# A change to a kernel

A Trainium2 kernel in raw Bass. Each change is traced through the code before it is run; then its result is given, and at the end why.

## The inputs

From the reference program:

~~~python
kernel_name = 'mk_adaln_d1_jaxref_r8_616be5'
~~~

The reference program's inputs, by name, type and shape:

~~~text
L0_attn_x: float32 [8, 512, 128]
L0_attn_Wq: float32 [128, 128]
L0_attn_Wk: float32 [128, 128]
L0_attn_Wv: float32 [128, 128]
L0_attn_Wo: float32 [128, 128]
L0_ffn_Wqkv: float32 [6, 128, 3072]
L0_ffn_q_scale: float32 [6, 64]
L0_ffn_k_scale: float32 [6, 64]
L0_ffn_Wo: float32 [6, 1024, 128]
L0_ffn_ln_g: float32 [6, 128]
L0_ffn_ln_b: float32 [6, 128]
L0_ffn_W1: float32 [6, 128, 682]
L0_ffn_b1: float32 [6, 682]
L0_ffn_W2: float32 [6, 341, 128]
L0_ffn_b2: float32 [6, 128]
L0_c: float32 [8, 128]
L0_wmod: float32 [128, 768]
~~~

## The kernel

This version passes the check below. Parts that the changes do not touch are left out, as marked.

~~~python
import concourse.bass as bass
from concourse import mybir
from contextlib import ExitStack
import numpy as np
BATCH, TOKENS, DIM = 8, 512, 128
P = 128
TILES = TOKENS // P
A_HEADS = 16
A_HDIM = DIM // A_HEADS
DEPTH, HEADS, HDIM, WINDOW = 6, 16, 64, 32
INNER = HEADS * HDIM
FF = int(DIM * 4 * 2 / 3)
PAIRS = HEADS // 2
# ... lines 14 to 20 left out
def constants():
# ... lines 22 to 30 left out
    for g in range(4):
        for hh in range(4):
            for e in range(4):
                for d in range(A_HDIM):
                    src, dst = A_HDIM * (4 * g + hh) + d, 32 * hh + A_HDIM * e + d
# ... lines 36 to 39 left out
    half = np.arange(0, HDIM, 2, dtype=f)
# ... lines 41 to 46 left out
    rope = np.zeros((2, TOKENS, 2, HDIM), f)
# ... lines 48 to 58 left out
class Tally:
# ... lines 60 to 62 left out
        self.last = [e for e in self.steady if e.endswith("'")]
    def at(self, n, name):
        if isinstance(n, int) and n == 0:
            return self.first.index(name) + 1
        if isinstance(n, int) and n == NSEQ:
            return len(self.first) + (NSEQ - 1) * len(self.steady) + self.last.index(name) + 1
        return (n - 1) * len(self.steady) + len(self.first) + self.steady.index(name) + 1
# ... lines 70 to 73 left out
class AttnTally:
# ... lines 75 to 86 left out
    def at(self, b, name):
        return self.start(b) + self.events(b).index(name) + 1
# ... lines 89 to 111 left out
FILLS = fill_order()
BY_VECTOR = ("wo0'", "wo1'", "mean'", "var'", "spread'", "up3'", "up4'", "up5'")
FILL = Tally(FILLS)
# ... lines 115 to 118 left out
def program(nc, t_in, out):
    f32, f32r, bf16 = mybir.dt.float32, mybir.dt.float32r, mybir.dt.bfloat16
    ALU, ACT, AX = mybir.AluOpType, mybir.ActivationFunctionType, mybir.AxisListType
    def need(eng, sem, value):
        if not isinstance(value, int) or value > 0:
            eng.wait_ge(sem, value)
    ctx = ExitStack()
    with ctx:
# ... lines 127 to 130 left out
        sb, _, _ = alloc(ctx)
        resT = sb("resT", [P, BATCH, TOKENS])
        ident = sb("ident", [P, P])
# ... lines 134 to 143 left out
NEWTON = 3
RSQRT_STEPS = 1 + 3 * NEWTON
def rsqrt(nc, dve, x, y, t, sem, base):
    first_guess(nc, x, y, sem)
    for i in range(NEWTON):
        newton(nc, dve, x, y, t, sem, base, i)
    dve.wait_ge(sem, base + RSQRT_STEPS)
def first_guess(nc, x, y, sem):
    i32, ALU = mybir.dt.int32, mybir.AluOpType
    nc.vector.tensor_scalar(y.bitcast(i32), x.bitcast(i32), -0.5, float(0x5F3759DF), ALU.mult, ALU.add).then_inc(sem, 1)
def newton(nc, dve, x, y, t, sem, base, i):
    ALU = mybir.AluOpType
    dve.wait_ge(sem, base + 3 * i + 1)
    nc.vector.tensor_tensor(t, y, y, ALU.mult).then_inc(sem, 1)
    dve.wait_ge(sem, base + 3 * i + 2)
    nc.vector.scalar_tensor_tensor(t, t, -0.5, x, ALU.mult, ALU.mult).then_inc(sem, 1)
    dve.wait_ge(sem, base + 3 * i + 3)
    nc.vector.scalar_tensor_tensor(y, t, 1.5, y, ALU.add, ALU.mult).then_inc(sem, 1)
def part_a(nc, t_in, alloc, need, x_attended, resT, ident, masks, causal_mask, ident_bf, mod, vecs):
# ... lines 163 to 165 left out
    with ctx:
        sb, ps, sem = alloc(ctx)
# ... lines 168 to 176 left out
        rope = sb("rope", [P, 4, TOKENS])
# ... lines 178 to 247 left out
        def _(sp):
# ... lines 249 to 251 left out
            sp.dma_start(ident[:, :], t_in["ident"]).then_inc(loaded, 16)
# ... lines 253 to 258 left out
            sp.dma_start(rope[:, :, :], t_in["a_rope"]).then_inc(loaded, 16)
            sp.dma_start(sel_raw[:, :, :], t_in["a_sel"].rearrange("p g s f -> p (g s) f")).then_inc(loaded, 16)
            sp.dma_start(xtok[:, :, :], xv).then_inc(x_in, 16)
            with nc.sync.Fori(1, BATCH) as b:
                sp.wait_ge(g_dve, A_DVE.at(b, "yt'"))
                tiles = bass.ds((b - 1) * TILES, TILES)
                sp.dma_start(x_attended[:, tiles, :], xtok[:, tiles, :]).then_inc(kept, 16)
            sp.wait_ge(g_dve, A_DVE.at(BATCH, "yt'"))
            tiles = slice((BATCH - 1) * TILES, BATCH * TILES)
            sp.dma_start(x_attended[:, tiles, :], xtok[:, tiles, :]).then_inc(kept, 16)
# ... lines 269 to 273 left out
        def _(pe):
# ... lines 275 to 277 left out
            nc.tensor.transpose(sc[1][:, 0:BATCH], c_row[:, :], ident[0:BATCH, 0:BATCH]).then_inc(tr_w, 1)
# ... lines 279 to 297 left out
            def body(b, cur, prev, nxt):
                def fill(name, body):
# ... lines 300 to 322 left out
                def scores(i):
                    h, j = units[i]
                    g, hh = divmod(h, 4)
                    if j == 0 and hh == 0:
                        pe.wait_ge(g_act, A_ACT.at(b, "g7") if g == 3 else A_ACT.start(b))
# ... lines 328 to 330 left out
                    bank, width = sc[i % 3], (j + 1) * P
# ... lines 332 to 402 left out
        def _(act):
# ... lines 404 to 411 left out
            def body(b, cur, prev, nxt):
                def out(name, *args, **kw):
                    act.wait_ge(g_fill, A_FILL.at(b, name))
# ... lines 415 to 468 left out
        def _(pool):
            nc.gpsimd.memset(values[:, :, :, :], 0.0).then_inc(val_z, 1)
            with nc.gpsimd.Fori(0, BATCH) as b:
                for u in range(NQ):
# ... lines 473 to 475 left out
                    nc.gpsimd.tensor_tensor(pr, pr, rden[:, u % 2, :].rearrange("p (h o) -> p h o", o=1)
                                            .broadcast_to([P, 4, w]), ALU.mult).then_inc(scaled, 1)
        @block.vector
        def _(dve):
            nc.vector.memset(vecs[:, :, :], 0.0).then_inc(vec_z, 1)
            dve.wait_ge(ev_w, 1)
            for i in range(2):
                src = wT[:, i, :].rearrange("p (a two) -> p a two", two=2)
                dst = wT[:, 4 + i, :].rearrange("p (a two) -> p a two", two=2)
                nc.vector.tensor_scalar(dst[:, :, 0:1], src[:, :, 1:2], -1.0, None, ALU.mult).then_inc(rot_w, 1)
                nc.vector.tensor_copy(dst[:, :, 1:2], src[:, :, 0:1]).then_inc(rot_w, 1)
# ... lines 487 to 495 left out
            nc.vector.tensor_scalar(both, both, 1.0, None, ALU.add).then_inc(mod_d, 1)
            nc.vector.tensor_scalar(sgn[:, :, :], gates, 0.0, 2.0, ALU.is_ge, ALU.mult).then_inc(mod_d, 1)
            dve.wait_ge(mod_d, 2)
            nc.vector.tensor_scalar(sgn[:, :, :], sgn[:, :, :], -1.0, None, ALU.add).then_inc(mod_d, 1)
            dve.wait_ge(mod_d, 3)
            nc.vector.tensor_tensor(gates, gates, sgn[:, :, :], ALU.mult).then_inc(mod_d, 1)
            dve.wait_ge(mod_d, 4)
            nc.vector.scalar_tensor_tensor(gates, gates, 0.25, sgn[:, :, :], ALU.max, ALU.mult).then_inc(mod_d, 1)
            dve.wait_ge(mod_d, 5)
            dve.wait_ge(x_in, 16)
            def body(b, cur, prev, nxt):
                def norm(seq, ahead, part):
                    base = norms_before(b, ahead) * 9
                    root = norms_before(b, ahead) * RSQRT_STEPS
# ... lines 510 to 512 left out
                    if part == 1:
# ... lines 514 to 518 left out
                        nc.vector.tensor_scalar(var[:, :].rearrange("p (t o) -> p t o", o=1), mv[:, :, 1:2], 1e-5, None,
                                                ALU.add).then_inc(st, 1)
# ... lines 521 to 524 left out
                    if part == 2 + NEWTON:
                        dve.wait_ge(rstd_d, root + RSQRT_STEPS)
                        for j in range(TILES):
                            nc.vector.tensor_scalar(xn[:, j:j + 1, :], xtok[:, bass.ds(seq * TILES + j, 1), :], mv[:, j, 0:1],
                                                    rstd[:, j:j + 1], ALU.subtract, ALU.mult).then_inc(nrm, 1)
# ... lines 530 to 535 left out
                for i in range(NU + LAG + 1):
# ... lines 537 to 539 left out
                    if prev and i == 10:
                        dve.wait_ge(g_fill, A_FILL.at(b, "yt'"))
                        xb = xtok[:, bass.ds((b - 1) * TILES, TILES), :]
                        nc.vector.tensor_tensor(xb, gbank("yt'")[:, :].rearrange("p (t f) -> p t f", t=TILES), xb,
                                                ALU.add).then_inc(g_dve, 1)
# ... lines 545 to 548 left out
                    if nxt and i == 19:
                        if prev:
                            dve.wait_ge(g_fill, A_FILL.at(b, "h2'"))
# ... lines 552 to 555 left out
                    if nxt and 28 <= i < 32:
                        name, (c, r) = ("q", "qr", "k", "kr")[i - 28], divmod(i - 28, 2)
                        dve.wait_ge(g_fill, A_FILL.at(b, name))
                        nc.vector.tensor_tensor((rot1, rot2)[r][:, c, :], gbank(name)[:, :], rope[:, i - 28, :],
                                                ALU.mult).then_inc(g_dve, 1)
                        if r:
                            dve.wait_ge(*gfree(b, name))
                            nc.vector.tensor_tensor(rot1[:, c, :], rot1[:, c, :], rot2[:, c, :], ALU.add).then_inc(rope_a, 1)
# ... lines 564 to 582 left out
def part_b(nc, t_in, alloc, need, resT, ident, win_mask, ident_bf, vecs):
# ... lines 584 to 586 left out
    with ctx:
        sb, ps, sem = alloc(ctx)
# ... lines 589 to 595 left out
        rope0 = sb("rope0", [P, 2, TILES, 2, HDIM])
        rope = sb("rope_b", [P, 2, TILES, 2, HDIM])
        qks = sb("qks", [P, 2, HDIM])
        mean_w = sb("mean_w", [P, P])
        xa_hi = sb("xa_hi", [P, WINDOW + TOKENS], f32r)
# ... lines 601 to 610 stand in the diff
        prob = [sb(f"prob_b{i}", [P, PAIRS, 2, KEYS]) for i in range(2)]
        rmax = sb("rmax", [P, 2, PAIRS])
        rsum = sb("rsum", [P, PAIRS, 2])
        rinv = sb("rinv", [P, PAIRS, 2])
        pT = sb("pT", [P, PAIRS, P])
        vown = sb("vown", [P, 2, 2, PAIRS, HDIM])
        vmoved = sb("vmoved", [P, 3, PAIRS, HDIM])
        otok = sb("otok_b", [P, PAIRS, 2, HDIM])
        oT = sb("oT_b", [P, PAIRS, TOKENS])
        first_raw = oT[:, :, :].rearrange("p q t -> p (q t)")
        x1 = sb("x1", [P, TOKENS])
# ... lines 622 to 625 left out
        dev = hid[:, 1, :].rearrange("p (t f) -> p t f", t=TILES)
        proj = [ps(f"proj{c}", [P, INNER]) for c in range(2)]
# ... lines 628 to 631 left out
        zeroed = sem("zeroed")
        w_hi_done = sem("w_hi_done"); w_lo_done = sem("w_lo_done")
        x_hi_done = sem("x_hi_done"); x_lo_done = sem("x_lo_done")
        moved = sem("moved"); add_done = sem("add_done")
        pe_passed = sem("pe_passed"); sp_passed = sem("sp_passed")
# ... lines 637 to 643 stand in the diff
        prob_done = sem("prob_done")
        xs_done = sem("xs_done"); xq_done = sem("xq_done")
        h_done = sem("h_done")
        vec_done = sem("vec_done"); res_done = sem("res_done")
        block = ctx.enter_context(nc.Block())
        wqkv = t_in["L0_ffn_Wqkv"]
        half_tokens = TOKENS // 2
        stage = [[(slice(0, 64), WINDOW, 0, half_tokens), (slice(64, P), WINDOW + 1, 0, half_tokens - 1)],
                 [(slice(0, 64), WINDOW + half_tokens, half_tokens, half_tokens),
                  (slice(64, P), WINDOW + half_tokens, half_tokens - 1, half_tokens)]]
# ... lines 654 to 658 left out
        def free_before(n, name):
            kind = FILL.first if isinstance(n, int) and n == 0 else \
                FILL.last if isinstance(n, int) and n == NSEQ else FILL.steady
            i = kind.index(name)
            for k in range(i - 1, -1, -1):
                if bank_of(kind[k]) == bank_of(name):
                    e = kind[k]
                    return (dve_free, DVE_FREE.at(n, e)) if e in BY_VECTOR else (act_free, ACT_FREE.at(n, e))
            if kind is FILL.first:
# ... lines 668 to 670 left out
        def _(sp):
            sp.dma_start(rope0[:, :, :, :, :], t_in["b_rope"]).then_inc(consts_in, 16)
            def load_qks(layer):
                for c, name in enumerate(("L0_ffn_q_scale", "L0_ffn_k_scale")):
                    sp.dma_start(qks[:, c, :], t_in[name][layer, :].broadcast_to([P, HDIM])).then_inc(qks_in, 16)
            load_qks(bass.ds(0, 1))
            def load_wo(layer):
                src = t_in["L0_ffn_Wo"][layer, :, :]
                sp.dma_start(wo[:, 0, :, :], src.rearrange("l (c p) f -> p (l c) f", p=P)).then_inc(wo_in, 16)
                for s in range(2):
                    sp.dma_start(wo[64 * s:64 * s + 64, 1, :, :],
                                 src.rearrange("l (c s p) f -> s p (l c) f", s=2, p=64)[1 - s, :, :, :]).then_inc(wo_in, 16)
# ... lines 683 to 687 left out
            for s in range(BATCH):
                chunk = slice(s * WCHUNK, (s + 1) * WCHUNK)
                sp.dma_start(first_raw[:, chunk], wqkv[0, :, chunk]).then_inc(raw_in, 16)
            load_wo(bass.ds(0, 1))
            load_ffn(bass.ds(0, 1))
            def body(n, cur, prev):
                for j in range(TILES):
                    if cur and j == 0:
# ... lines 696 to 702 stand in the diff
                        if j == 1:
                            sp.wait_ge(fill, FILL.at(n, "wo1'"))
                            load_wo(layer)
                        if j == 3:
                            sp.wait_ge(fill, FILL.at(n, "down'"))
                            load_ffn(layer)
                    if cur:
                        sp.wait_ge(act_free, ACT_FREE.at(n, f"V{j}1"))
                        sp.sem_inc(sp_passed, 1)
                        if j or prev:
                            sp.wait_ge(fill, FILL.at(n, f"O{(j - 1) % TILES}1" + ("" if j else "'")))
                        own, before = vown[:, j % 2, :, :, :], vown[:, 1 - j % 2, :, :, :]
                        for dst, k, rows, src, b in ((64, 0, 64, own[0:64], 1), (0, 0, 64, own[64:P], 1),
# ... lines 716 to 718 left out
                            sp.dma_start(vmoved[dst:dst + rows, k, :, :], src[:, b, :, :]).then_inc(moved, 16)
            pipelined(sp, nc.sync, body)
        @block.tensor
        def _(pe):
            pe.wait_ge(zeroed, 6)
            def body(n, cur, prev):
                m = n - 1
                parity = (n // BATCH) % 2
                def begin(name):
                    need(pe, *free_before(n, name))
                    return ring[bank_of(name)]
                def split_product(bank, x_cols, w_cols):
                    nc.tensor.matmul(bank, xa_hi[:, x_cols], w_cols(w_hi), start=True, stop=False)
                    nc.tensor.matmul(bank, xa_hi[:, x_cols], w_cols(w_lo), start=False, stop=False)
                    return nc.tensor.matmul(bank, xa_lo[:, x_cols], w_cols(w_hi), start=False, stop=True)
                def project(j, q, c):
                    if j == 0 and c == 0:
                        pe.wait_ge(x_lo_done, 2 + q * 4)
                        pe.wait_ge(w_lo_done, BATCH + q)
                    if j == 2 and c == 0:
# ... lines 739 to 745 stand in the diff
                            return w[:, bass.ds(par, 1), off:off + 512]
                        last = split_product(proj[c][:, k * 512:(k + 1) * 512], xcols, cols)
                    last.then_inc(proj_full, 1)
                def values(t, b):
                    start = WINDOW + t * P
                    bank = begin(f"V{t}{b}")
                    def cols(w):
                        return w[:, bass.ds(parity, 1), 2 * INNER:3 * INNER].rearrange(
                            "p o (q h d) -> p (o q) h d", h=2, d=HDIM)[:, :, b, :]
                    split_product(bank[:, :], slice(start, start + P), cols).then_inc(fill, 1)
                def transpose_probs(t, mark):
                    pe.wait_ge(prob_done, (m if mark else n) * 4 + t + 1)
                    for i in range(2):
                        bank = begin(f"P{t}{i}{mark}")
                        for p in range(4):
                            last = nc.tensor.transpose(bank[:, p * P:(p + 1) * P], prob[t % 2][:, 4 * i + p, :, :].rearrange("p s k -> p (s k)"), ident[:, :])
                        last.then_inc(fill, 1)
                def weigh(t, mark):
                    pe.wait_ge(act_free, ACT_FREE.at(n, f"P{t}1{mark}"))
                    pe.wait_ge(moved, ((m if mark else n) * 4 + t + 1) * 7 * 16)
                    for s in range(2):
                        bank = begin(f"O{t}{s}{mark}")[:, :].rearrange("p (q k) -> p q k", q=PAIRS)
                        pe.sem_inc(pe_passed, 1)
                        for p in range(PAIRS):
                            for w in range(4):
# ... lines 771 to 773 left out
                                last = nc.tensor.matmul(
                                    bank[32 * w:32 * w + 32, p, :], pT[64 * s:64 * s + 64, p, 32 * w:32 * w + 32],
                                    v[64 * s:64 * s + 64, :], start=True, stop=True)
                        last.then_inc(fill, 1)
                def turn(t, mark):
                    pe.wait_ge(act_free, ACT_FREE.at(n, f"O{t}1{mark}"))
                    for i in range(2):
                        bank = begin(f"Q{t}{i}{mark}")
                        for p in range(4):
                            last = nc.tensor.transpose(bank[:, p * P:(p + 1) * P],
                                                       otok[:, 4 * i + p, :, :].rearrange("p s d -> p (s d)"), ident[:, :])
                        last.then_inc(fill, 1)
                def feed_down():
                    pe.wait_ge(w2_in, n * 32)
                    pe.wait_ge(dve_free, DVE_FREE.at(n, "up5'"))
                    bank = begin("down'")
                    for i, (o, w) in enumerate(FFC):
                        last = nc.tensor.matmul(bank[:, :], w2[0:w, i, :], hid[0:w, i, :], start=(i == 0), stop=(i == 2))
                    last.then_inc(fill, 1)
# ... lines 793 to 803 stand in the diff
                    if k == 0:
                        need(pe, sub_done, n * 4 + j)
                        for s in range(2):
                            mask = win_mask[j].rearrange("p (o k) -> p o k", o=1).broadcast_to([P, PAIRS, KEYS])
                            nc.tensor.matmul(scr[:, s, :, :], ident_bf, mask, start=True, stop=True)
                    else:
                        pe.sem_inc(pe_passed, 1)
                    for p in range(4 * k, 4 * k + 4):
                        for b in range(2):
                            for w in range(4):
                                s = b ^ (w // 2)
                                rows = slice(64 * b, 64 * b + 64)
# ... lines 816 to 824 left out
                def output(i):
                    pe.wait_ge(wo_in, n * 48)
                    pe.wait_ge(act_free, ACT_FREE.at(n, "Q31'"))
                    bank = begin(f"wo{i}'")
                    for p in range(PAIRS):
                        ot = oT[:, p, :].rearrange("p (t i k) -> p t i k", t=TILES, i=2)[:, :, i, :]
                        last = nc.tensor.matmul(bank[:, 0:TOKENS // 2], wo[:, i, p, :], ot, start=(p == 0),
                                                stop=(p == PAIRS - 1))
                    last.then_inc(fill, 1)
                def feed_up(pieces):
                    pe.wait_ge(w1_in, n * 16)
                    pe.wait_ge(h_done, m + 1)
                    for i in pieces:
                        o, w = FFC[i % 3]
                        o += FF if i < 3 else 0
                        bank = begin(f"up{i}'")
                        nc.tensor.matmul(bank[0:w, :], w1[:, o:o + w], xc[:, :], start=True, stop=True).then_inc(fill, 1)
                for j in range(TILES):
                    t, mark = (j - 1) % TILES, "'" if j == 0 else ""
                    on = prev if j == 0 else cur
                    ahead = (j + 1, n) if j < TILES - 1 else (0, n + 1)
                    if prev and j == 3:
                        feed_up((0, 1))
                    if cur:
                        project(*ahead, 0)
# ... lines 850 to 853 left out
                    if cur:
                        transpose_qk(j, 0)
                        if j == 1:
                            project(*ahead, 1)
                            transpose_qk(j, 1)
                        else:
                            transpose_qk(j, 1)
                            project(*ahead, 1)
# ... lines 862 to 870 left out
                    if prev and j == 2:
                        pe.wait_ge(xq_done, m + 1)
                        bank = begin("var'")
                        for i in range(TILES):
                            last = nc.tensor.matmul(bank[:, i:i + 1], xq[:, i * P:(i + 1) * P], mean_w[:, 0:1],
                                                    start=True, stop=True)
                        last.then_inc(fill, 1)
# ... lines 878 to 885 left out
                    if prev and j == 1:
                        pe.wait_ge(xs_done, n * 2)
                        bank = begin("mean'")
                        nc.tensor.matmul(bank[:, :], mean_w[:, :], xs[:, :], start=True, stop=True).then_inc(fill, 1)
                    if prev and j == 2:
                        pe.wait_ge(spread_done, m + 1)
                        bank = begin("spread'")
                        for i in range(TILES):
                            last = nc.tensor.transpose(bank[:, i * P:(i + 1) * P], dev[:, i, :], ident[:, :])
                        last.then_inc(fill, 1)
# ... lines 896 to 905 left out
        def _(act):
            act.wait_ge(zeroed, 6)
            def stage_hi(seq, half):
                for rows, col, tok, width in stage[half]:
# ... lines 910 to 915 left out
            for s in range(BATCH):
                chunk = slice(s * WCHUNK, (s + 1) * WCHUNK)
                split_hi(slice(0, 1), chunk, BATCH * 16, first_raw[:, chunk].rearrange("p (o f) -> p o f", o=1))
            stage_hi(slice(0, 1), 0)
            def body(n, cur, prev):
                m = n - 1
                def empty(name, dst, src=None):
                    act.wait_ge(fill, FILL.at(n, name))
                    nc.scalar.activation(dst, ring[bank_of(name)][:, :] if src is None else src, ACT.Copy).then_inc(act_free, 1)
                def squares_of(j, q, c):
                    act.wait_ge(proj_full, q * 8 + 2 * j + c + 1)
                    need(act, ss_done, q * 8 + 2 * j + c)
                    nc.scalar.activation(squares[:, :], proj[c][:, :], ACT.Square).then_inc(sq_done, 1)
# ... lines 929 to 931 left out
                for j in range(TILES):
                    t, mark = (j - 1) % TILES, "'" if j == 0 else ""
                    on = prev if j == 0 else cur
                    ahead = (j + 1, n) if j < TILES - 1 else (0, n + 1)
                    def qk_out(k):
                        for c, dst in enumerate((qT[:, 4 * k:4 * k + 4, :],
                                                 kT[:, 4 * k:4 * k + 4, WINDOW + j * P:WINDOW + (j + 1) * P])):
                            name = f"T{j}{2 * k + c}"
                            empty(name, dst, ring[bank_of(name)][:, :].rearrange("p (q k) -> p q k", q=4))
                    def values_out(b):
                        name = f"V{j}{b}"
                        if b == 0:
                            need(act, moved, (n * 4 + j) * 7 * 16)
                        empty(name, vown[:, j % 2, b, :, :],
                              ring[bank_of(name)][:, :].rearrange("p (q d) -> p q d", q=PAIRS))
                    if prev and j == 3:
                        for i in range(3):
                            w = FFC[i][1]
                            act.wait_ge(fill, FILL.at(n, f"up{i}'"))
                            nc.scalar.activation(hid[0:w, i, :], ring[bank_of(f"up{i}'")][0:w, :], ACT.Gelu,
                                                 bias=vec[0:w, 6 + i:7 + i]).then_inc(act_free, 1)
                    if cur:
                        squares_of(*ahead, 0)
                        qk_out(0)
                        squares_of(*ahead, 1)
                    if cur:
                        qk_out(1)
                    if prev and j == 1:
                        act.wait_ge(dve_free, DVE_FREE.at(n, "wo1'"))
# ... lines 961 to 981 left out
                    if prev and j == 2:
                        act.wait_ge(vec_done, n)
                        act.wait_ge(dve_free, DVE_FREE.at(n, "spread'"))
# ... lines 985 to 991 left out
                    if prev and j == 1:
                        act.wait_ge(dve_free, DVE_FREE.at(n, "mean'"))
# ... lines 994 to 1001 left out
                    if prev and j == 3:
                        act.wait_ge(fill, FILL.at(n, "down'"))
# ... lines 1004 to 1007 left out
        def _(pool):
# ... lines 1009 to 1015 left out
            def split_lo(parity, off, count, src=None):
                pool.wait_ge(w_hi_done, count)
                nc.gpsimd.tensor_tensor(w_lo[:, parity, off], w_raw[:, :].rearrange("p (o f) -> p o f", o=1) if src is None else src,
                                        w_hi[:, parity, off].bitcast(f32), ALU.subtract).then_inc(w_lo_done, 1)
            def load_vec(layer):
                nc.gpsimd.tensor_copy(vec[:, :].rearrange("p (v o) -> p v o", o=1), vecs[:, :, layer]).then_inc(vec_done, 1)
            for s in range(BATCH):
                chunk = slice(s * WCHUNK, (s + 1) * WCHUNK)
# ... lines 1024 to 1061 stand in the diff
                            pr, pr, rinv[:, :, :].rearrange("p q (s o) -> p q s o", o=1).broadcast_to([P, PAIRS, 2, KEYS]),
                            ALU.mult).then_inc(prob_done, 1)
                        if j == 1:
                            split_lo(bass.ds((n // BATCH + 1) % 2, 1), bass.ds((n % BATCH) * WCHUNK, WCHUNK), n + 1 + BATCH)
                if prev:
                    seq = bass.ds((n - 1) % BATCH, 1)
                    pool.wait_ge(act_free, ACT_FREE.at(n, "down'"))
                    nc.gpsimd.tensor_tensor(resT[:, seq, :], xc[:, :].rearrange("p (o t) -> p o t", o=1),
                                            x1[:, :].rearrange("p (o t) -> p o t", o=1), ALU.add).then_inc(res_done, 1)
# ... lines 1071 to 1074 left out
        def _(dve):
            dve.wait_ge(zeroed, 6)
            dve.wait_ge(consts_in, 16)
            def stage_lo(seq, half, count):
                for i, (rows, col, tok, width) in enumerate(stage[half]):
                    dve.wait_ge(x_hi_done, count + i + 1)
                    nc.vector.tensor_tensor(xa_lo[rows, col:col + width], resT[rows, seq, tok:tok + width],
                                            xa_hi[rows, col:col + width].bitcast(f32), ALU.subtract).then_inc(x_lo_done, 1)
# ... lines 1083 to 1134 stand in the diff
                        return ap.rearrange("p o (t i k) -> p (o t) i k", t=TILES, i=2)[:, :, i, :]
                    nc.vector.tensor_tensor(part(r3(x1[:, :])),
# ... lines 1137 to 1148 stand in the diff
                    if prev and j == 1 and not cur:
                        dve.wait_ge(res_done, n - 1)
                        add_attention(0)
                        add_attention(1)
# ... lines 1153 to 1159 stand in the diff
                        stage_lo(bass.ds(n % BATCH, 1), 1, 2 + n * 4)
                    if cur and j == 2:
# ... lines 1162 to 1170 stand in the diff
                        dve.wait_ge(max_done, n * 4 + j + 1)
                        nc.vector.tensor_tensor(
# ... lines 1173 to 1178 stand in the diff
                    if prev and j == 2:
                        dve.wait_ge(fill, FILL.at(n, "spread'"))
                        nc.vector.tensor_tensor(xc[:, :], xc[:, :], ring[bank_of("spread'")][:, :], ALU.mult).then_inc(dve_free, 1)
                    if prev and j == 3:
                        for i in range(3):
                            w = FFC[i][1]
                            name = f"up{3 + i}'"
                            dve.wait_ge(act_free, ACT_FREE.at(n, f"up{i}'"))
                            dve.wait_ge(fill, FILL.at(n, name))
# ... lines 1188 to 1208 stand in the diff
    ALU, ACT = mybir.AluOpType, mybir.ActivationFunctionType
    ctx = ExitStack()
    with ctx:
        sb, ps, sem = alloc(ctx)
        yt = [ps(f"yt{i}", [P, TOKENS]) for i in range(2)]
# ... lines 1214 to 1222 left out
        def _(pe):
            for b in range(BATCH):
                pe.wait_ge(scaled, b + 1)
                need(pe, added, b - 1)
                for j in range(TILES):
                    last = nc.tensor.transpose(yt[b % 2][:, j * P:(j + 1) * P], resT[:, b, j * P:(j + 1) * P], ident[:, :])
                last.then_inc(turned, 1)
        @block.vector
        def _(dve):
            for b in range(BATCH):
# ... lines 1233 to 1235 left out
                nc.vector.tensor_tensor(xb, yt[b % 2][:, :].rearrange("p (t f) -> p t f", t=TILES), xb, ALU.add).then_inc(added, 1)
        @block.sync
        def _(sp):
            for b in range(BATCH):
                tiles = slice(b * TILES, (b + 1) * TILES)
                sp.dma_start(xtok[:, tiles, :], x_attended[:, tiles, :]).then_inc(x_back, 16)
# ... lines 1242 to 1264 left out
~~~

## The check

Each version is built for the chip and then run in the instruction-level simulator with its race detector on. The run must end, and the outputs must be finite and agree with the reference within bounds. A version can fail by a data race, a semaphore race, a deadlock, NaN or inf, wrong values, a read of memory that it has not written, or a refusal by the build. The simulator fills memory that was never written with NaN and refuses most reads of bytes that still belong to an earlier tile. The race detector takes semaphore waits and drains, with what follows from them, as order. Queue order serves between TensorE's matmuls and transposes, except in the row-tile case below; on another engine it does not order a compute instruction's write after an earlier compute instruction's read, whatever the distance. It also counts as data races, when nothing orders them, two engines on one PSUM bank and 32-partition quadrant, reads included; two matmuls from different row tiles of one tiling mode into one bank and quadrant; and two Pool instructions in which different Q7 cores both read or both write the same 16 partitions, the cores being counted from each operand's start partition. A wait on an engine's compute instruction covers its earlier compute instructions. Most reads of SBUF or PSUM bytes last written under another tensor's name are refused, padding included.

## Change 1, to the kernel above

~~~diff
--- before.py
+++ after.py
@@ -601,10 +601,9 @@
         xa_lo = sb("xa_lo", [P, WINDOW + TOKENS], f32r)
         squares = sb("squares", [P, INNER])
         sums = sb("sums", [P, 2 * HEADS + TILES])
-        rnorm = sb("rnorm", [P, 2 * HEADS + TILES])
+        rnorm = sb("rnorm", [P, 2, 2 * HEADS + TILES])
         rtmp = sb("rtmp", [P, 2 * HEADS + TILES])
-        qkn = sb("qkn", [P, 2, INNER])
-        rc = sb("rc", [P, 2, INNER])
+        rc = sb("rc", [P, 2, 2, INNER])
         rs = sb("rs", [P, 2, INNER])
         qT = sb("qT", [P, PAIRS, P])
         kT = sb("kT", [P, PAIRS, WINDOW + TOKENS])
@@ -637,7 +636,7 @@
         rope_done = sem("rope_done")
         proj_full = sem("proj_full"); sq_done = sem("sq_done"); ss_done = sem("ss_done")
         clamp_done = sem("clamp_done"); spread_done = sem("spread_done")
-        rn_done = sem("rn_done"); qkn_done = sem("qkn_done"); rc_done = sem("rc_done"); rs_done = sem("rs_done")
+        rn_done = sem("rn_done"); straight_done = sem("straight_done"); turned_done = sem("turned_done"); unit_done = sem("unit_done")
         fill = sem("fill"); act_free = sem("act_free"); dve_free = sem("dve_free")
         scr_full = sem("scr_full"); max_done = sem("max_done"); sub_done = sem("sub_done")
         exp_done = sem("exp_done"); sum_done = sem("sum_done"); inv_done = sem("inv_done")
@@ -696,7 +695,7 @@
                         sp.wait_ge(w_lo_done, BATCH + n)
                         src = wqkv[bass.ds((n // BATCH + 1) % DEPTH, 1), :, bass.ds((n % BATCH) * WCHUNK, WCHUNK)]
                         sp.dma_start(w_raw[:, :], src.rearrange("l p f -> p (l f)")).then_inc(raw_in, 16)
-                        sp.wait_ge(rope_done, n * 3 + 3)
+                        sp.wait_ge(rope_done, n * 6 + 6)
                         load_qks(bass.ds(((n + 1) // BATCH) % DEPTH, 1))
                     if cur and prev:
                         layer = bass.ds(n // BATCH, 1)
@@ -739,7 +738,7 @@
                         pe.wait_ge(x_lo_done, 4 + q * 4)
                     xcols = slice(WINDOW + j * P, WINDOW + (j + 1) * P)
                     par = (q // BATCH) % 2
-                    need(pe, qkn_done, q * 8 + 2 * j + c - 1)
+                    need(pe, turned_done, q * 8 + 2 * j + c - 1)
                     for k in range(2):
                         off = c * INNER + k * 512
                         def cols(w, off=off):
@@ -793,11 +792,11 @@
                 def transpose_qk(j, i):
                     k, c = divmod(i, 2)
                     if k == 0:
-                        pe.wait_ge(add_done, n * 8 + 2 * j + c + 1)
+                        pe.wait_ge(unit_done, n * 8 + 2 * j + c + 1)
                     bank = begin(f"T{j}{i}")
                     for p in range(4):
                         o = (4 * k + p) * P
-                        last = nc.tensor.transpose(bank[:, p * P:(p + 1) * P], rc[:, c, o:o + P], ident[:, :])
+                        last = nc.tensor.transpose(bank[:, p * P:(p + 1) * P], rc[:, j % 2, c, o:o + P], ident[:, :])
                     last.then_inc(fill, 1)
                 def score(j, k):
                     pe.wait_ge(act_free, ACT_FREE.at(n, f"T{j}{2 * k + 1}"))
@@ -1024,38 +1023,42 @@
                 split_lo(slice(0, 1), chunk, s + 1, first_raw[:, chunk].rearrange("p (o f) -> p o f", o=1))
             load_vec(slice(0, 1))
             def body(n, cur, prev):
-                def make_rope(q):
-                    need(pool, rs_done, q * 8)
-                    need(pool, rc_done, q * 8)
+                def make_rope(half, q):
+                    tiles = slice(2 * half, 2 * half + 2)
+                    need(pool, turned_done, q * 8 - 4 + 4 * half)
                     pool.wait_ge(qks_in, q * 32 + 32)
-                    nc.gpsimd.tensor_tensor(rope[:, 0, :, :, :], rope0[:, 0, :, :, :],
-                                            qks[:, :, :].rearrange("p (o c) d -> p o c d", o=1).broadcast_to([P, TILES, 2, HDIM]), ALU.mult).then_inc(rope_done, 1)
+                    nc.gpsimd.tensor_tensor(rope[:, 0, tiles, :, :], rope0[:, 0, tiles, :, :],
+                                            qks[:, :, :].rearrange("p (o c) d -> p o c d", o=1).broadcast_to([P, 2, 2, HDIM]), ALU.mult).then_inc(rope_done, 1)
                     for s in range(2):
                         h, o = slice(32 * s, 32 * s + 32), slice(32 - 32 * s, 64 - 32 * s)
-                        nc.gpsimd.tensor_tensor(rope[:, 1, :, :, h], rope0[:, 1, :, :, h],
-                                                qks[:, :, o].rearrange("p (o c) d -> p o c d", o=1).broadcast_to([P, TILES, 2, HDIM // 2]), ALU.mult).then_inc(rope_done, 1)
-                    pool.wait_ge(rope_done, q * 3 + 3)
-                def turned_half(j, q):
+                        nc.gpsimd.tensor_tensor(rope[:, 1, tiles, :, h], rope0[:, 1, tiles, :, h],
+                                                qks[:, :, o].rearrange("p (o c) d -> p o c d", o=1).broadcast_to([P, 2, 2, HDIM // 2]), ALU.mult).then_inc(rope_done, 1)
+                def add_halves(j, q):
                     for c in range(2):
-                        u = 2 * j + c
-                        pool.wait_ge(qkn_done, q * 8 + u + 1)
-                        need(pool, add_done, q * 8 + u - 1)
-                        src = qkn[:, c, :].rearrange("p (h s d) -> p h s d", h=HEADS, s=2)
-                        dst = rs[:, c, :].rearrange("p (h s d) -> p h s d", h=HEADS, s=2)
-                        tab = rope[:, 1, j, c, :].rearrange("p (o s d) -> p o s d", o=1, s=2)
-                        for s in range(2):
-                            ins = nc.gpsimd.tensor_tensor(dst[:, :, s, :], src[:, :, 1 - s, :],
-                                                          tab[:, :, s, :].broadcast_to([P, HEADS, HDIM // 2]),
-                                                          ALU.mult)
-                        ins.then_inc(rs_done, 1)
+                        u = q * 8 + 2 * j + c
+                        pool.wait_ge(turned_done, u + 1)
+                        nc.gpsimd.tensor_tensor(rc[:, j % 2, c, :], rc[:, j % 2, c, :], rs[:, c, :], ALU.add).then_inc(add_done, 1)
+                def scale_heads(j, q):
+                    pool.wait_ge(rn_done, (q * 4 + j + 1) * RSQRT_STEPS)
+                    for c in range(2):
+                        pool.wait_ge(add_done, q * 8 + 2 * j + c + 1)
+                        dst = rc[:, j % 2, c, :].rearrange("p (h d) -> p h d", h=HEADS)
+                        nc.gpsimd.tensor_tensor(dst, dst, rnorm[:, j % 2, c * HEADS:(c + 1) * HEADS].rearrange(
+                            "p (h o) -> p h o", o=1).broadcast_to([P, HEADS, HDIM]), ALU.mult).then_inc(unit_done, 1)
                 if isinstance(n, int) and n == 0:
-                    make_rope(0)
-                    turned_half(0, 0)
+                    make_rope(0, 0)
+                    make_rope(1, 0)
+                    add_halves(0, 0)
+                    scale_heads(0, 0)
                 if cur:
                     for j in range(TILES):
+                        ahead = (j + 1, n) if j < TILES - 1 else (0, n + 1)
+                        if j == 2:
+                            make_rope(0, n + 1)
+                        add_halves(*ahead)
                         if j == 3:
-                            make_rope(n + 1)
-                        turned_half(*((j + 1, n) if j < TILES - 1 else (0, n + 1)))
+                            make_rope(1, n + 1)
+                        scale_heads(*ahead)
                         pool.wait_ge(inv_done, n * 4 + j + 1)
                         pr = prob[j % 2][:, :, :, :]
                         nc.gpsimd.tensor_tensor(
@@ -1083,52 +1086,48 @@
             stage_lo(slice(0, 1), 0, 0)
             def body(n, cur, prev):
                 m = n - 1
-                def norms_of(j, q, layer_norm=False):
+                def turns_of(j, q):
                     for c in range(2):
-                        dve.wait_ge(sq_done, q * 8 + 2 * j + c + 1)
+                        u = q * 8 + 2 * j + c
+                        dve.wait_ge(sq_done, u + 1)
                         nc.vector.tensor_reduce(sums[:, c * HEADS:(c + 1) * HEADS],
                                                 squares[:, :].rearrange("p (h d) -> p h d", h=HEADS),
                                                 AX.X, ALU.add).then_inc(ss_done, 1)
+                        if c == 0:
+                            dve.wait_ge(rope_done, q * 6 + (3 if j < 2 else 6))
+                        need(dve, unit_done, u - 3)
+                        src = proj[c][:, :].rearrange("p (h s d) -> p h s d", h=HEADS, s=2)
+                        nc.vector.tensor_tensor(
+                            rc[:, j % 2, c, :].rearrange("p (h d) -> p h d", h=HEADS),
+                            proj[c][:, :].rearrange("p (h d) -> p h d", h=HEADS),
+                            rope[:, 0, j, c:c + 1, :].broadcast_to([P, HEADS, HDIM]), ALU.mult).then_inc(straight_done, 1)
+                        need(dve, add_done, u - 1)
+                        dst = rs[:, c, :].rearrange("p (h s d) -> p h s d", h=HEADS, s=2)
+                        tab = rope[:, 1, j, c, :].rearrange("p (o s d) -> p o s d", o=1, s=2)
+                        nc.vector.tensor_tensor(dst, src[:, :, ::-1, :], tab.broadcast_to([P, HEADS, 2, HDIM // 2]),
+                                                ALU.mult).then_inc(turned_done, 1)
+                def norms_of(j, q, layer_norm=False):
                     dve.wait_ge(ss_done, q * 8 + 2 * j + 2)
                     ss = sums[:, 0:2 * HEADS]
                     nc.vector.tensor_scalar(ss, ss, 1e-24, None, ALU.max).then_inc(clamp_done, 1)
                     if layer_norm:
                         variance()
                     dve.wait_ge(clamp_done, q * 4 + j + 1)
+                    need(dve, unit_done, q * 8 + 2 * j - 2)
                     w = 2 * HEADS + (TILES if layer_norm else 0)
-                    rsqrt(nc, dve, sums[:, 0:w], rnorm[:, 0:w], rtmp[:, 0:w], rn_done, (q * 4 + j) * RSQRT_STEPS)
+                    rsqrt(nc, dve, sums[:, 0:w], rnorm[:, j % 2, 0:w], rtmp[:, 0:w], rn_done, (q * 4 + j) * RSQRT_STEPS)
                     if layer_norm:
-                        spread()
+                        spread(j % 2)
                 def variance():
                     dve.wait_ge(fill, FILL.at(n, "var'"))
                     nc.vector.tensor_scalar(sums[:, 2 * HEADS:], ring[bank_of("var'")][:, 0:TILES], 1e-5, None, ALU.add)\
                       .then_inc(dve_free, 1)
                     dve.wait_ge(dve_free, DVE_FREE.at(n, "var'"))
-                def spread():
-                    nc.vector.tensor_copy(dev, rnorm[:, 2 * HEADS:].rearrange("p (t o) -> p t o", o=1).broadcast_to([P, TILES, P]))\
+                def spread(buf):
+                    nc.vector.tensor_copy(dev, rnorm[:, buf, 2 * HEADS:].rearrange("p (t o) -> p t o", o=1).broadcast_to([P, TILES, P]))\
                       .then_inc(spread_done, 1)
                 def r3(ap):
                     return ap.rearrange("p (o t) -> p o t", o=1)
-                def normalise(c, j, q):
-                    u = q * 8 + 2 * j + c
-                    need(dve, rs_done, u - 1)
-                    nc.vector.tensor_tensor(
-                        qkn[:, c, :].rearrange("p (h d) -> p h d", h=HEADS),
-                        proj[c][:, :].rearrange("p (h d) -> p h d", h=HEADS),
-                        rnorm[:, c * HEADS:(c + 1) * HEADS].rearrange("p (h o) -> p h o", o=1).broadcast_to([P, HEADS, HDIM]),
-                        ALU.mult).then_inc(qkn_done, 1)
-                def straight_half(c, j, q):
-                    if j == 0 and c == 0:
-                        dve.wait_ge(rope_done, q * 3 + 3)
-                    dve.wait_ge(qkn_done, q * 8 + 2 * j + c + 1)
-                    nc.vector.tensor_tensor(
-                        rc[:, c, :].rearrange("p (h d) -> p h d", h=HEADS),
-                        qkn[:, c, :].rearrange("p (h d) -> p h d", h=HEADS),
-                        rope[:, 0, j, c:c + 1, :].broadcast_to([P, HEADS, HDIM]), ALU.mult).then_inc(rc_done, 1)
-                def add_halves(c, j, q):
-                    dve.wait_ge(rs_done, q * 8 + 2 * j + c + 1)
-                    dve.wait_ge(rc_done, q * 8 + 2 * j + c + 1)
-                    nc.vector.tensor_tensor(rc[:, c, :], rc[:, c, :], rs[:, c, :], ALU.add).then_inc(add_done, 1)
                 def add_attention(i):
                     dve.wait_ge(fill, FILL.at(n, f"wo{i}'"))
                     def part(ap):
@@ -1137,12 +1136,8 @@
                                             ring[bank_of(f"wo{i}'")][:, 0:TOKENS // 2].rearrange("p (t k) -> p t k", t=TILES),
                                             part(resT[:, seq, :]), ALU.add).then_inc(dve_free, 1)
                 if isinstance(n, int) and n == 0:
+                    turns_of(0, 0)
                     norms_of(0, 0)
-                    for c in range(2):
-                        normalise(c, 0, 0)
-                        straight_half(c, 0, 0)
-                    for c in range(2):
-                        add_halves(c, 0, 0)
                 seq = bass.ds(m % BATCH, 1)
                 for j in range(TILES):
                     ahead = (j + 1, n) if j < TILES - 1 else (0, n + 1)
@@ -1153,7 +1148,7 @@
                     if prev and cur and j == 1:
                         add_attention(0)
                     if cur:
-                        norms_of(*ahead, j == 2 and prev)
+                        turns_of(*ahead)
                     if prev and cur and j == 1:
                         add_attention(1)
                     if cur and j == 0:
@@ -1162,9 +1157,9 @@
                         stage_lo(bass.ds((n + 1) % BATCH, 1), 0, 4 + n * 4)
                     if prev and not cur and j == 2:
                         variance()
-                        rsqrt(nc, dve, sums[:, 2 * HEADS:], rnorm[:, 2 * HEADS:], rtmp[:, 2 * HEADS:], rn_done,
+                        rsqrt(nc, dve, sums[:, 2 * HEADS:], rnorm[:, 1, 2 * HEADS:], rtmp[:, 2 * HEADS:], rn_done,
                               (n * 4 + 1) * RSQRT_STEPS)
-                        spread()
+                        spread(1)
                     if cur:
                         dve.wait_ge(scr_full, n * 4 + j + 1)
                         nc.vector.tensor_reduce(rmax[:, :, :], scr[:, :, :, :], AX.X, ALU.max).then_inc(max_done, 1)
@@ -1173,6 +1168,7 @@
                             prob[j % 2][:, :, :, :].rearrange("p q s k -> p s q k"), scr[:, :, :, :],
                             rmax[:, :, :].rearrange("p s (q o) -> p s q o", o=1).broadcast_to([P, 2, PAIRS, KEYS]),
                             ALU.subtract).then_inc(sub_done, 1)
+                        norms_of(*ahead, j == 2 and prev)
                     if prev and j == 1:
                         dve.wait_ge(fill, FILL.at(n, "mean'"))
                         nc.vector.tensor_tensor(xc[:, :], xs[:, :], ring[bank_of("mean'")][:, :], ALU.subtract).then_inc(dve_free, 1)
@@ -1188,21 +1184,11 @@
                             nc.vector.scalar_tensor_tensor(hid[0:w, i, :], ring[bank_of(name)][0:w, :], vec[0:w, 3 + i:4 + i],
                                                            hid[0:w, i, :], ALU.add, ALU.mult).then_inc(dve_free, 1)
                     if cur:
-                        dve.wait_ge(rn_done, (ahead[1] * 4 + ahead[0] + 1) * RSQRT_STEPS)
-                        normalise(0, *ahead)
                         dve.wait_ge(exp_done, n * 4 + j + 1)
                         nc.vector.tensor_reduce(rsum[:, :, :], prob[j % 2][:, :, :, :], AX.X, ALU.add).then_inc(sum_done, 1)
-                    if cur:
-                        normalise(1, *ahead)
                         dve.wait_ge(sum_done, n * 4 + j + 1)
                         need(dve, prob_done, n * 4 + j)
                         nc.vector.reciprocal(rinv[:, :, :], rsum[:, :, :]).then_inc(inv_done, 1)
-                        for c in range(2):
-                            dve.wait_ge(fill, FILL.at(n, f"T{j}{2 + c}"))
-                            straight_half(c, *ahead)
-                    if cur:
-                        for c in range(2):
-                            add_halves(c, *ahead)
             pipelined(dve, nc.vector, body)
 def part_c(nc, out, alloc, need, x_attended, resT, ident, mod):
     f32 = mybir.dt.float32
~~~

### Trace

1. The hunks in order.
- Buffers: `rnorm` gains a two-slot axis, `rc` becomes `[P, 2, 2, INNER]`, `qkn` goes.
- Semaphores: `qkn_done`, `rc_done`, `rs_done` become `straight_done`, `turned_done`, `unit_done`.
- SP: the scale reload waits on `rope_done` 6 per sequence.
- PE: `project` waits on `turned_done`; `transpose_qk` waits on `unit_done` and reads `rc[:, j % 2]`.
- Pool: `make_rope` works on two tiles; `add_halves` and `scale_heads` replace `turned_half`.
- DVE: `turns_of` reads `proj` and `rope`, writes `rc` and `rs`; `norms_of` moves behind the score subtraction; `normalise`, `straight_half`, `add_halves` go, with their `fill` waits on T2 and T3.

2. Space. `rc` grows by 8192 bytes and `qkn` frees 8192; `rnorm` grows by 36*4 = 144 bytes. The semaphore count stays level. The growth is small.

3. Algebra. The old product was (proj * norm) * table for both halves, then a sum. The new one sums the halves first and multiplies by the norm per head. The norm is constant over a head's 64 columns, and the rotation stays inside a head, so it factors out. `src[:, :, ::-1, :]` gives half 1-s under table half s, as the old loop did. Shapes are [P,16,2,32] on all three operands.

4. Operand legality. Each DVE multiply has one PSUM input, `proj[c]`, and one SBUF input, `rope`. The Trainium skill's PSUM page allows one tensor input from PSUM for a Vector instruction. The new Pool instructions touch only `rc`, `rs`, `rnorm`, `rope`, `rope0`, `qks`, all SBUF and all starting at partition 0, so the cores keep their own partitions. The reversed slice is a regular pattern with a negative step; nothing printed shows the builder refusing it.

5. Is `proj` overwritten early? Number tiles g = 4q+j, units u = 2g+c. PE waits `turned_done` u-1, which is the turn of tile g-1, same c. The straight multiply comes before that turn on DVE, and both follow `sq_done`, so ACT's read is covered too. For g=1, c=0 the wait is 1; for the last tile, g=4*NSEQ, c=1, it is 8*NSEQ. DVE reads `proj[c]` only after ACT has squared it, so the two never share its banks.

6. Is `rc` overwritten while read? The write for tile g needs `unit_done` u-3, which is tile g-2's unit c: for g=2, c=0, value 1. That covers Pool. PE's transposes of tile g-2 must also be over. DVE runs `turns_of(g)` in trip g-1, after trip g-2's `dve.wait_ge(scr_full, ...)`. `score` waits for `act_free` of T{j}1 and T{j}3, hence for all four transposes of that tile. The removed `fill` waits are replaced by this chain.

7. `rs` has one slot per c. DVE waits `add_done` u-1, tile g-1's sum of the same c: g=1, c=0 gives 1. Pool waits `turned_done` u+1 before adding, which also covers the straight multiply. `scale_heads` waits on `add_done` u+1 before the in-place product, so Pool's own read after write is ordered.

8. `rnorm` slot g%2: DVE waits `unit_done` 2g-2, both units of tile g-2. Pool waits (g+1)*RSQRT_STEPS on `rn_done`, matching base g*RSQRT_STEPS. Layer norm occurs with ahead j=3, slot 1, and `spread(j % 2)` reads slot 1. In the drain trip n=NSEQ the last base was 4n, so (4n+1)*RSQRT_STEPS is right, again slot 1. Columns 32 to 35 are written by that rsqrt before `spread` reads them.

9. `sums`: the next reduce follows `rsqrt`, which waits for its final step. The clamp is waited for through `clamp_done` g+1. `squares` is guarded by `ss_done` as before.

10. The tables. `make_rope(0, n+1)` needs `turned_done` 8n+4, exactly tiles 0 and 1 of n. `make_rope(1, n+1)` needs 8n+8, all four. DVE waits 6q+3 for tiles 0 and 1, 6q+6 for 2 and 3. For n=0: Pool raises 6 at the start, then 9 in trip 2 and 12 in trip 3; DVE asks for 9 in its trip 3. SP waits 6n+6 before overwriting `qks`, and Pool waits (n+2)*32 before reading it; SP needs only counts from the preceding trip.

11. Is there a cycle between DVE and Pool? In trip g, DVE turns g+1, needing unit g-1 and add g. Pool supplied add g and unit g in its trip g-1. Then DVE waits for scores of g, which need unit g, already supplied. After the subtraction it makes the norms of g+1, on which Pool's scaling waits. Pool then waits on `inv_done` g+1, whose DVE chain does not ask for unit g+1. `need(dve, prob_done, g)` is Pool's previous trip. In trip 3, DVE's turn of tile 0 needs rope 6n+9 from Pool's trip 2, which asks for nothing later.

12. Does moving `variance()` behind `scr_full` block PE? At j=2, the var' bank is freed only after the scores. If PE needed that bank before finishing score 2, it would hang. The fill order and the lines on either side of `if prev and j == 2` on PE are left out, so this place cannot be closed from the print. ACT's later `dve_free` wait for spread' follows in the same trip order. The order of DVE releases itself, wo0', wo1', mean', var', spread', is unchanged.

13. Same-engine leftovers: `rsum` is read by the reciprocal after `sum_done`, and `rinv` is guarded by `prob_done` g. The next `rsum` reduce comes after later DVE self-waits such as `clamp_done`, which cover the earlier read.

14. Weighing. Every count checked meets its producer. The riskiest access is DVE's overwrite of `rc` after the transposes, closed by the `scr_full` wait of the previous trip. What stays open is a hang at var' and, less likely, a refusal of the reversed slice. The forecast is a pass.

Verdict before the run: it passes the check (chance of passing: 79 in 100).

### Result

The version failed with a data race.

~~~text
RaceCondition: Single-core race (core 0)
WRITE(x1) without proper synchronization with prior op READ(x1) which is Pool instruction #221, but this WRITE is only synchronized with Pool instructions through #220.
Prior Instruction I-8142 :  PL TensorTensor out=[dt.float32@resT_set:R[Pool_tmp_8149][[4096, 128], [1, 512]]] in=[dt.float32@xc_set:[[512, 128], [1, 512]], dt.float32@x1_set:[[512, 128], [1, 512]]] op=AluOpType.add  update:S[res_done]++1
Current Instruction I-8514 : DVE TensorTensor out=[dt.float32@x1_set:[[512, 128], [128, 4], [1, 64]]] in=[dt.float32@ring0_set:[[512, 128], [1, 256]], dt.float32@resT_set:R[DVE_tmp_8521][[4096, 128], [128, 4], [1, 64]]] op=AluOpType.add  update:S[dve_free]++1
~~~

## Trying a fix

The prior op is Pool's #221, `resT = xc + x1`, the last printed step of its trip n-1. The current op is DVE's `add_attention`, which rewrites `x1` in trip n at j == 1 and is ordered only behind Pool's #220. The old `add_halves(c, *ahead)` of trip n, j == 0, waited for `rs_done`, raised by Pool after that addition. The change removed it. Now `turns_of` at j == 0 asks for `add_done` u-1 and the reciprocal for `prob_done` 4n, both raised by Pool before the addition; `turns_of` at j == 1 would cover it, but follows `add_attention(0)`. The repair must order the write behind addition n-1, which raises `res_done` to n-1. The branch for `not cur` already waits so; the other branch needs the same, ahead of both halves.

~~~diff
--- before.py
+++ after.py
@@ -1147,4 +1147,5 @@
                         add_attention(1)
                     if prev and cur and j == 1:
+                        need(dve, res_done, n - 1)
                         add_attention(0)
                     if cur:
~~~

Additions begin in trip 1, so `res_done` stands at n-1 after trip n-1, and the wait covers the reads of `x1` and `xc`. It needs only trip n-1's `down'`, which the old chain also required, so no new cycle is expected. The failing write lies in trip 2 or later, so DVE had already completed trip 1, its var' step included. Left-out lines or the drain trip may still hide another lost order. Chance of passing: 85 in 100.

The patched version passed the check.

The run confirms that ordering DVE's write behind Pool's addition n-1 removes the reported race, and that no further fault shows in the simulator; the patched version was not run on a chip. The patch cures the fault. It keeps the whole change. The overlap it ends, `add_attention(0)` starting while Pool's previous residual addition is unfinished, is the fault itself. The printed code shows no other place that needs the same wait.

## Why change 1 failed

The deciding rule is the check's: a wait on an engine's compute instruction covers that engine's earlier compute instructions, not its later ones. Before the change the order was a by-product of a wait meant for another buffer, so nothing at the write itself protected it in the steady trips. A chip could be harmed: the Trainium skill's architecture page says engines run in parallel and synchronize only through semaphores. How often it would strike is not run.

The trace in hindsight. No step visited `x1`. Step 6 says "The removed `fill` waits are replaced by this chain", but no step asked what else the removed `dve.wait_ge(rs_done, q * 8 + 2 * j + c + 1)` ordered. Steps 6 to 8 checked the new waits only for their own buffers.

The printed `if prev:` block of Pool and the drain trip's explicit `res_done` wait pointed at the missing order in the steady trips.

Step 14's "Every count checked meets its producer" did not establish order for unchanged accesses. Its judgement that the overwrite of `rc` was the riskiest access was wrong, and its list of what stays open left out the write of `x1`, so its forecast of a pass was false. The doubts it left, a hang at `var'` and a refused reversed slice, did not come about: the patched version keeps both the moved `variance()` and the slice.

To carry over. When a change moves work between engines and deletes or loosens a cross-engine wait, list the earlier instructions which that wait covered, on the awaited engine and, through that engine's own waits, on others, including reads of buffers the change never names. For each one that conflicts with a later access which the deleted wait had ordered behind it, recount whether a remaining chain of waits still orders the two.
